# A change to a kernel

A Trainium2 kernel in raw Bass. Each change is traced through the code before it is run; then its result is given, and at the end why.

## The inputs

The reference program's inputs, by name, type and shape:

~~~text
L0_attn_hidden_states: float32 [4, 1024, 512]
L0_attn_Wq: float32 [512, 512]
L0_attn_Wk: float32 [512, 512]
L0_attn_Wv: float32 [512, 512]
L0_attn_Wo: float32 [512, 512]
L0_attn_bank_weights: float32 [16, 4]
L0_attn_memories: float32 [4, 16, 32, 32]
L0_attn_memory_norms: float32 [4, 16, 32]
L0_ffn_w_gate: float32 [512, 2048]
L0_ffn_w_up: float32 [512, 2048]
L0_ffn_w_down: float32 [2048, 512]
L0_c: float32 [4, 512]
L0_wmod: float32 [512, 3072]
~~~

## The kernel

This version passes the check below. Parts that the changes do not touch are left out, as marked.

~~~python
from contextlib import ExitStack
import concourse.bass as bass
from concourse import mybir
F32 = mybir.dt.float32
F32R = mybir.dt.float32r
BF16 = mybir.dt.bfloat16
U16 = mybir.dt.uint16
ALU = mybir.AluOpType
ACT = mybir.ActivationFunctionType
AX_X = mybir.AxisListType.X
P = 128
D = 512
T = 512
S = T // P
SLOTS = 2
K = D // P
B = 4
NB = 4
DH = 32
HG = P // DH
HALF = P // 2
PAIR = 2
J = 4
CH = 512
LN_EPS = 1e-5
NORM_EPS = 1e-6
X_RING = 3
WARM = 8
QUAD = P // DH
SA, CA, GA, SB, CB, GB = range(6)
def adaln_kernel(nc, x, wqT, woT, bank_w, mem_hd, norm_hd, w_gate, w_up, w_down, cT, wmod, out):
    tokens = x.shape[0]
    NT = tokens // T
    TB = NT // B
    hidden = w_gate.shape[1]
    CHUNKS = hidden // CH
    PASSES = CHUNKS // SLOTS
    NT2 = NT * PASSES
    x1_dram = nc.dram_tensor("x1_scratch", (tokens, D), F32, kind="Internal").ap()
    acc_dram = nc.dram_tensor("acc_scratch", (tokens, D), F32, kind="Internal").ap()
    bits_dram = nc.dram_tensor("xn2_bits_scratch", (NT, T, 2 * D), U16, kind="Internal").ap()
    gate_dram = nc.dram_tensor("gates_scratch", (2, B, D), F32, kind="Internal").ap()
    def tiled(dram):
        return dram.rearrange("(t p s) d -> t p s d", p=P, s=S)
    x_t, x1_t, acc_t, out_t = tiled(x), tiled(x1_dram), tiled(acc_dram), tiled(out)
    with ExitStack() as ctx:
        def sem(name):
            return ctx.enter_context(nc.semaphore(name))
        bank = [ctx.enter_context(nc.psum_tensor(f"bank{i}", [P, 512], F32)) for i in range(8)]
        w_raw = ctx.enter_context(nc.sbuf_tensor("w_raw", [P, K * CH], F32))
        mods = ctx.enter_context(nc.sbuf_tensor("mods", [P, 4, K, B], F32))
        gate_w, up_w, down_w = [None] * SLOTS, [None] * SLOTS, [None] * SLOTS
        gate_w[0] = [ctx.enter_context(nc.sbuf_tensor(f"gate_w0_{half}", [P, K, J, P], F32R)) for half in ("hi", "lo")]
        with ExitStack() as phase_a:
            def sba(name, shape, dt=F32):
                return phase_a.enter_context(nc.sbuf_tensor(name, shape, dt))
            wq_hi = sba("wq_hi", [P, K, D], F32R)
            wq_lo = sba("wq_lo", [P, K, D], F32R)
# ... lines 59 to 70 left out
            with ExitStack() as setup_only:
                wmod_sb = setup_only.enter_context(nc.sbuf_tensor("wmod_sb", [P, 2, K, D], F32))
# ... lines 73 to 96 left out
            gates = sba("gates", [P, 2, P])
            gate_sign = sba("gate_sign", [P, 2, P])
            mod_rows = gate_sign
            first_rows = gates
            ln_raw = sba("ln_raw", [P, 2, S, 6])
            ln_mv = sba("ln_mv", [P, 2, S, 2])
            eps_col = sba("eps_col", [P, 1])
            ln_sd = sba("ln_sd", [P, 2, S])
            ln_rstd = sba("ln_rstd", [P, 2, S])
            ln_shift = sba("ln_shift", [P, 2, S])
        def sbb(name, shape, dt=F32):
            return ctx.enter_context(nc.sbuf_tensor(name, shape, dt))
        def in_halves(name, shape):
            return [sbb(f"{name}_hi", shape, F32R), sbb(f"{name}_lo", shape, F32R)]
# ... lines 111 to 113 left out
        with ExitStack() as first_tile:
            bitsT_first = first_tile.enter_context(nc.sbuf_tensor("bitsT_first", [P, K, 2, T], U16))
# ... lines 116 to 130 left out
        over_x1_rest = over_x1[:, 1]
        gb_row = over_x1_rest[:, 0]
        bitsT = over_x1_rest[:, 1:3].bitcast(U16).rearrange("p k (h n) -> p k h n", h=2)
        up_w[1] = in_halves("up_w1", [P, K, J, P])
        down_w[0] = in_halves("down_w0", [P, J, D])
        down_w[1] = in_halves("down_w1", [P, J, D])
        small_in, norm_in, wq_in, wo_in = map(sem, ("small_in", "norm_in", "wq_in", "wo_in"))
        wmod_in = [sem(f"wmod_in{i}") for i in range(6)]
        x_in = [sem(f"x_in{i}") for i in range(X_RING)]
        gates_out, ga_in, x1_out, bits_out = map(sem, ("gates_out", "ga_in", "x1_out", "bits_out"))
        ident_zero, ident_ready, consts_ready, setup_dve = map(sem, (
            "ident_zero", "ident_ready", "consts_ready", "setup_dve"))
        silu_c_ready, mods_mm, rows_mm, rows_done, gates_mm, active_mm, mods_ready, gates_ready = map(sem, (
# ... lines 144 to 148 left out
        bn1_done, ag1_done, bn2_done, ag2_done = map(sem, ("bn1_done", "ag1_done", "bn2_done", "ag2_done"))
        sd_done, rstd_done, shift_done = (
            [sem(f"{name}{i + 1}") for i in range(2)] for name in ("sd_done", "rstd_done", "shift_done"))
# ... lines 152 to 155 left out
        norm_done, norm_rows_done, normT_done, clip_done, recip_done = map(sem, (
            "norm_done", "norm_rows_done", "normT_done", "clip_done", "recip_done"))
        banks_done, banks_r_done, half_sum_done, comb_done = map(sem, (
            "banks_done", "banks_r_done", "half_sum_done", "comb_done"))
        combT_done, combT_hi_done, combT_lo_done = map(sem, ("combT_done", "combT_hi_done", "combT_lo_done"))
        wo_done, attn_scaled_done, x1_done = map(sem, ("wo_done", "attn_scaled_done", "x1_done"))
        xn2_done, bits_done = map(sem, ("xn2_done", "bits_done"))
        w_in = [sem(f"w_in{i}") for i in range(3 * CHUNKS)]
        w_hi_done, w_lo_dve, w_lo_pool = map(sem, ("w_hi_done", "w_lo_dve", "w_lo_pool"))
        bits_in, bits_joined, h2_done, h2_hi_done, h2_lo_done = map(sem, (
            "bits_in", "bits_joined", "h2_done", "h2_hi_done", "h2_lo_done"))
        gate_done, up_done, silu_done, h_done, abs_done = map(sem, (
            "gate_done", "up_done", "silu_done", "h_done", "abs_done"))
# ... lines 169 to 177 left out
        def w_stage(c, m):
            return y if (c, m) == (1, 1) else w_raw[:].rearrange("p (a b) -> p a b", b=CH)
        def w_split_views(c, m):
            hi, lo = (gate_w, up_w, down_w)[m][c % SLOTS]
            raw = w_stage(c, m)
            if m < 2:
                raw = raw.rearrange("q k (j p) -> q k j p", j=J)
            return hi, lo, raw
        SPLITS = [(0, 0), (0, 1), (1, 0), (1, 1), (0, 2), (1, 2),
                  (2, 0), (2, 1), (3, 0), (3, 1), (2, 2), (3, 2)]
        RANK = {cm: i for i, cm in enumerate(SPLITS)}
        DVE_SPLITS = 4
# ... lines 190 to 194 left out
        LAST_ITEM = 2 * NT2 - 1
        LAST_HALVES = [slice(0, T // 2), slice(T // 2, T)]
        def place(t):
            return (t + 1) % X_RING
        @block.sync
        def _(sp):
# ... lines 201 to 203 left out
                def load_mod(block_, place_):
                    sp.dma_start(place_, wmod_k[:, block_]).then_inc(wmod_in[block_], 16)
# ... lines 206 to 231 left out
            def store_x1(t):
                sp.wait_ge(x1_done, 4 * t + 4)
                sp.dma_start(x1_t[t], x_ring[:, place(t)]).then_inc(x1_out, 16)
            def store_bits(t):
                sp.wait_ge(bits_done, 4 * t + 4)
                sp.dma_start(bits_dram[t].rearrange("(s p) c -> p s c", p=P), xn2_bits).then_inc(bits_out, 16)
            def load_bits(t2, half, tile=None):
                tile = t2 if tile is None else tile
                sp.dma_start(bitsT.rearrange("p k h n -> p (k h) n"), bits_dram[tile][:, half * D:(half + 1) * D],
                             transpose=True).then_inc(bits_in, 16)
            def load_w(cm):
                sp.dma_start(w_stage(*cm), w_dram(*cm)).then_inc(w_in[RANK[cm]], 16)
            for t in range(1, NT):
                if t == NT - 1:
                    sp.wait_ge(h1_lo_done, 4 * NT)
                    sp.dma_start(bitsT_first[:].rearrange("p k h n -> p (k h) n"), bits_dram[0],
                                 transpose=True).then_inc(bits_in, 16)
                store_x1(t - 1)
                if t + 2 < NT:
                    sp.wait_ge(xn2_done, 4 * t)
                    sp.wait_ge(x1_out, 16 * t)
                    sp.dma_start(x_ring[:, place(t + 2)], x_t[t + 2]).then_inc(x_in[place(t + 2)], 16)
                if t == 1:
                    sp.wait_ge(w_lo_dve, 1)
                    load_w((0, 1))
                if t == NT - 1:
                    sp.wait_ge(xn2_done, 4 * t)
                    sp.wait_ge(x1_out, 16 * t)
                    load_w((1, 1))
                    sp.wait_ge(w_lo_dve, 2)
                    load_w((1, 0))
                store_bits(t - 1)
            store_x1(NT - 1)
            sp.wait_ge(xn2_done, 4 * NT)
            sp.wait_ge(x1_out, 16 * NT)
            load_bits(1, 0)
            store_bits(NT - 1)
            sp.wait_ge(w_lo_dve, 3)
            load_w((0, 2))
            sp.wait_ge(w_lo_dve, 4)
            def load_y(src, tile):
                sp.dma_start(y, src[tile]).then_inc(y_in, 16)
                sp.dma_start(gb_row, gate_dram[1, tile // TB].partition_broadcast(P)).then_inc(y_in, 16)
            def store_y(dst, tile, t2):
                sp.wait_ge(y_done, 4 * t2 + 4)
                sp.dma_start(dst[tile], y).then_inc(y_out, 16)
                sp.wait_ge(y_out, 16 * (t2 + 1))
# ... lines 279 to 285 left out
            with sp.Fori(1, NT - 2) as t:
                sp.wait_ge(bits_joined, 4 * t + 6)
                load_bits(t + 1, 1)
                store_y(acc_t, t - 1, t - 1)
                load_y(x1_t, t)
                sp.wait_ge(bits_joined, 4 * t + 8)
                load_bits(t + 2, 0)
            t = NT - 2
            sp.wait_ge(bits_joined, 4 * t + 6)
            load_bits(t + 1, 1)
            store_y(acc_t, t - 1, t - 1)
            load_y(x1_t, t)
            sp.wait_ge(bits_joined, 4 * t + 8)
# ... lines 299 to 375 left out
            def tile(t, first=False, last=False):
                for s in range(S):
                    u = 4 * t + s
                    r = banks_r[s % 2][:].rearrange("p k n c -> p (k n c)").rearrange(
                        "p (b n c) -> p b n c", n=NB, c=HALF)
                    for i in range(2):
                        blocks = slice(i * K, (i + 1) * K)
                        pool.wait_ge(banks_r_done, 4 * u + 2 * i + 2)
                        nc.gpsimd.tensor_tensor(r[:, blocks, 0:2], r[:, blocks, 0:2], r[:, blocks, 2:4],
                                                ALU.add).then_inc(half_sum_done, 1)
                        pool.wait_ge(half_sum_done, 2 * u + i + 1)
                        if i == 0 and not (first and s == 0):
                            pool.wait_ge(combT_done, u)
                        ins = nc.gpsimd.tensor_tensor(combined[:].rearrange("p k (b c) -> p (k b) c", c=HALF)[:, blocks],
                                                      r[:, blocks, 0], r[:, blocks, 1], ALU.add)
                    ins.then_inc(comb_done, 1)
                    if last and s < 2:
                        h2_low(0, (s,))
                    if not last and s in (1, 2):
                        h1_low(t + 1, (2 * s - 2, 2 * s - 1))
                if not last:
                    sigma_low(t + 1)
# ... lines 398 to 406 left out
            def split_w(cm):
                hi, lo, raw = w_split_views(*cm)
                pool.wait_ge(w_hi_done, RANK[cm] + 1)
                for k in range(K):
                    ins = nc.gpsimd.tensor_tensor(lo[:, k], raw[:, k], hi[:, k].bitcast(F32), ALU.subtract)
                ins.then_inc(w_lo_pool, 1)
# ... lines 413 to 423 left out
            def tile_b(t2, last=False):
                hs_low(2 * t2 - 1)
                hs_low(2 * t2)
                if not last:
                    h2_low(t2 + 1)
# ... lines 429 to 454 left out
        def _(act):
# ... lines 456 to 458 left out
            def normalize(t, which, dst, done):
                act.wait_ge(shift_done[which], t + 1)
                for s in range(S):
                    nc.scalar.activation(dst[:, s], x_ring[:, place(t), s], ACT.Identity,
                                         bias=ln_shift[:, which, s:s + 1],
                                         scale=ln_rstd[:, which, s:s + 1]).then_inc(done, 1)
            def ln_sqrt(t, which):
                act.wait_ge((ag1_done, ag2_done)[which], 4 * t + 4)
                nc.scalar.activation(ln_sd[:, which], ln_mv[:, which, :, 1], ACT.Sqrt,
                                     bias=eps_col[:]).then_inc(sd_done[which], 1)
# ... lines 469 to 500 left out
            def split_bits(t, blocks):
                for s in blocks:
                    act.wait_ge(xn2_done, 4 * t + s + 1)
                    if s == 0:
                        act.wait_ge(bits_out, 16 * t)
                    words = xn2[:, s].bitcast(U16).rearrange("p (k d h) -> p k h d", k=K, h=2)
                    nc.scalar.activation(xn2_bits[:, s].rearrange("p (k h d) -> p k h d", k=K, h=2), words,
                                         ACT.Copy).then_inc(bits_done, 1)
            def sigma_exp(t, g, first=False):
                act.wait_ge(q_done, 4 * t + g + 1)
                if not (first and g < 2):
                    act.wait_ge(sigma_done, 4 * t + g - 1)
                nc.scalar.activation(exp_q[:, g % 2], bank[g][:], ACT.Relu, scale=-1.0).then_inc(neg_done, 1)
                act.wait_ge(neg_done, 4 * t + g + 1)
                nc.scalar.activation(exp_q[:, g % 2], exp_q[:, g % 2], ACT.Exp, scale=-1.0).then_inc(exp_done, 1)
            def sigma_high(t, g):
                act.wait_ge(sigma_done, 4 * t + g + 1)
                nc.scalar.activation(sigma_hi[:, g], sigma[:, g], ACT.Copy).then_inc(sigma_hi_done, 1)
            def sigma_all(t, first=False, between=lambda: None, before_high=lambda: None):
                sigma_exp(t, 0, first)
                between()
                sigma_exp(t, 1, first)
                sigma_high(t, 0)
                sigma_exp(t, 2)
                sigma_high(t, 1)
                before_high()
                sigma_exp(t, 3)
                sigma_high(t, 2)
                sigma_high(t, 3)
            def norm_copy(t):
                act.wait_ge(norm_done, 4 * t + 4)
                nc.scalar.activation(norm_rows[:], bank[7][:], ACT.Copy).then_inc(norm_rows_done, 1)
            def combT_high(u, par, warm=True):
                act.wait_ge(combT_done, u + 1)
                if warm:
                    act.wait_ge(wo_done, u - 1)
                nc.scalar.activation(combT_hi[par][:].rearrange("p k n -> p (k n)"), bank[4 + par][:],
                                     ACT.Copy).then_inc(combT_hi_done, 1)
            ln_sqrt(0, 0)
            normalize(0, 0, xn1, xn1_done)
# ... lines 541 to 544 left out
            def memories_high():
                act.wait_ge(mem_bd_ready, 1)
                nc.scalar.activation(mem_hi[:], xn2[:, :, 0:NB * HALF], ACT.Copy).then_inc(mem_hi_ready, 1)
            def wo_high():
                act.wait_ge(wo_in, 16)
                nc.scalar.activation(wo_hi[:], set_up_stage[:], ACT.Copy).then_inc(wo_hi_ready, 1)
            sigma_all(0, first=True, between=wo_high, before_high=memories_high)
            for i in range(2):
                act.wait_ge(gate_sign_done, i + 1)
                nc.scalar.activation(gates[:, i], bank[4 + i][:, 0:P], ACT.Abs, scale=2.0).then_inc(gate_abs_done, 1)
            def copy_row(i):
                act.wait_ge(gates_ready, 1)
                act.wait_ge(rows_mm, QUAD * (i + 3))
                nc.scalar.activation(mod_rows[:, i], bank[5 + 2 * i][:, 0:P], ACT.Copy).then_inc(rows_done, 1)
            def tile(t, first=False, last=False):
                for s in range(S):
                    u = 4 * t + s
                    def transposed():
                        if not (first and s == 0):
                            combT_high(u - 1, (s - 1) % 2, warm=not (first and s <= 2))
                    if s == 0:
                        norm_copy(t)
                        if not last:
                            ln_sqrt(t + 1, 0)
                            normalize(t + 1, 0, xn1, xn1_done)
                    if first and s in (1, 3):
                        copy_row(s // 2)
                    if s == 1:
                        if first or last:
                            transposed()
                        else:
                            h1_split(t + 1, before_last=transposed, part=0)
                    if s == 2:
                        if last:
                            transposed()
                        else:
                            h1_split(t + 1, before_last=transposed, part=None if first else 1)
                        if not first and not last:
                            ln_sqrt(t - 1, 1)
                            normalize(t - 1, 1, xn2, xn2_done)
                    if s == 3:
                        if not first and not last:
                            split_bits(t - 1, (0, 1))
                        transposed()
                        if last:
                            normalize(t - 1, 1, xn2, xn2_done)
                            split_bits(t - 1, (0, 1))
                    if last and s == 0:
                        for k in (0, 1):
                            join_h2(0, 0, k)
                            h2_high(0, (k,))
                    if last and s == 1:
                        split_w(SPLITS[1])
                    if last and s in (1, 2):
                        join_h2(0, 0, s + 1)
                        h2_high(0, (s + 1,))
                    if last and s == 2:
                        ln_sqrt(t - 1, 1)
                    if first and s == 3:
                        split_w(SPLITS[0])
                def h2_rest():
                    if not first:
                        split_bits(t - 1, (2, 3))
                if last:
                    h2_rest()
                else:
                    sigma_all(t + 1, between=h2_rest, before_high=lambda: combT_high(4 * t + 3, 1))
            def split_w(cm):
                hi, _, raw = w_split_views(*cm)
                act.wait_ge(w_in[RANK[cm]], 16)
                nc.scalar.activation(hi[:], raw, ACT.Copy).then_inc(w_hi_done, 1)
            def join_h2(t2, tile, k):
                is_first = isinstance(t2, int) and t2 == 0
                bits = bitsT_first[:, k] if is_first else bitsT[:, k % 2]
                if k == 0 and not is_first:
                    act.wait_ge(h2_lo_done, 4 * t2)
                act.wait_ge(bits_in, 32 * t2 + 16 * (k // 2) if not is_first else 16)
                nc.scalar.activation(h2_raw[:, k].bitcast(U16).rearrange("p (n h) -> p h n", h=2), bits,
                                     ACT.Copy).then_inc(bits_joined, 1)
                act.wait_ge(bits_joined, 4 * t2 + k + 1)
                b = tile // TB
                nc.scalar.activation(h2_raw[:, k], h2_raw[:, k], ACT.Identity, bias=mods[:, 2, k, bass.ds(b, 1)],
                                     scale=mods[:, 3, k, bass.ds(b, 1)]).then_inc(h2_done, 1)
            def h2_high(t2, blocks=range(K)):
                for k in blocks:
                    act.wait_ge(h2_done, 4 * t2 + k + 1)
                    nc.scalar.activation(h2_hi[:, k], h2_raw[:, k], ACT.Copy).then_inc(h2_hi_done, 1)
            tile(0, first=True)
            act.wait_ge(wa_lo, 1)
            act.wait_ge(mods_ready, 2)
            with act.Fori(1, NT - 1) as t:
                tile(t)
            tile(NT - 1, last=True)
            combT_high(4 * NT - 1, 1)
            def hs_high(n, first=False):
                if not first:
                    act.wait_ge(down_done, 4 * n)
                for j in range(J):
                    act.wait_ge(kept_done, 4 * n + j + 1)
                    nc.scalar.activation(hs_hi[:, j], h_abs[:, j], ACT.Copy).then_inc(hs_hi_done, 1)
            def hs_high_last(half):
                if half == 0:
                    act.wait_ge(up_done, 8 * NT2)
                toks = LAST_HALVES[half]
                for j in range(J):
                    act.wait_ge(kept_done, 4 * (LAST_ITEM + half) + j + 1)
                    nc.scalar.activation(h2_hi[:, j, toks], h_abs[:, j, toks], ACT.Copy).then_inc(hs_hi_done, 1)
            def silu(n, j, first=False):
                act.wait_ge(gate_done, 4 * n + j + 1)
                if not (first and j < 2):
                    act.wait_ge(h_done, 4 * n + j - 1)
                nc.scalar.activation(silu_g[:, j % 2], bank[2 * (j % 2)][:], ACT.Silu).then_inc(silu_done, 1)
            def absolute(n, cc, j, first=False):
                act.wait_ge(h_done, 4 * n + j + 1)
                if not first:
                    act.wait_ge(hs_lo_done, 4 * n - 4 + j + 1)
                nc.scalar.activation(h_abs[:, j], h_act[:, cc, j], ACT.Abs).then_inc(abs_done, 1)
            def item(n, cc, between={}, started=0):
                if started == 0:
                    silu(n, 0)
                for j in range(J):
                    if started <= j + 1 < J:
                        silu(n, j + 1)
                    absolute(n, cc, j)
                    if j in between:
                        between[j]()
            def tile_b(t2, tile=None, last=False):
                def join(k):
                    return lambda: join_h2(t2 + 1, tile, k)
                hs_high(2 * t2 - 1)
                item(2 * t2, 0, {} if last else {0: join(0), 1: join(1)})
                hs_high(2 * t2)
                item(2 * t2 + 1, 1, {} if last else {0: join(2), 1: join(3)})
                if not last:
                    act.wait_ge(up_done, 8 * t2 + 8)
                    h2_high(t2 + 1)
            last_tile = NT - 1
            silu(0, 0, first=True)
            ln_sqrt(last_tile, 1)
            silu(0, 1, first=True)
            normalize(last_tile, 1, xn2, xn2_done)
            split_w(SPLITS[2])
            absolute(0, 0, 0, first=True)
            split_bits(last_tile, (0, 1))
            silu(0, 2)
            absolute(0, 0, 1, first=True)
            split_bits(last_tile, (2, 3))
            act.wait_ge(x1_done, 4 * NT)
            split_w(SPLITS[3])
            silu(0, 3)
            absolute(0, 0, 2, first=True)
            absolute(0, 0, 3, first=True)
            silu(1, 0)
            act.wait_ge(bits_out, 16 * NT)
            split_w(SPLITS[4])
            silu(1, 1)
            join_h2(1, 1, 0)
            join_h2(1, 1, 1)
            hs_high(0, first=True)
            item(1, 1, {0: lambda: split_w(SPLITS[5]), 1: lambda: join_h2(1, 1, 2), 2: lambda: join_h2(1, 1, 3)},
                 started=2)
            act.wait_ge(up_done, 8)
            h2_high(1)
            with act.Fori(1, NT - 1) as t2:
                tile_b(t2, t2 + 1)
            t2 = NT - 1
            hs_high(2 * t2 - 1)
            item(2 * t2, 0, {0: lambda: join_h2(NT, 0, 0), 1: lambda: join_h2(NT, 0, 1)})
            act.wait_ge(up_done, 8 * t2 + 4)
            split_w(SPLITS[6])
            hs_high(2 * t2)
# ... lines 716 to 736 left out
        def _(dve):
# ... lines 738 to 742 left out
            def ln_stats(t, which, s, done):
                nc.vector.bn_stats(ln_raw[:, which, s], x_ring[:, place(t), s]).then_inc(done, 1)
            def ln_aggregate(t, which, ag):
                for s in range(S):
                    nc.vector.bn_aggr(ln_mv[:, which, s], ln_raw[:, which, s]).then_inc(ag, 1)
            def ln_scalars(t, which):
                dve.wait_ge(sd_done[which], t + 1)
                nc.vector.reciprocal(ln_rstd[:, which], ln_sd[:, which]).then_inc(rstd_done[which], 1)
                dve.wait_ge(rstd_done[which], t + 1)
                nc.vector.scalar_tensor_tensor(out=ln_shift[:, which], in0=ln_mv[:, which, :, 0], scalar=-1.0,
                                               in1=ln_rstd[:, which], op0=ALU.mult,
                                               op1=ALU.mult).then_inc(shift_done[which], 1)
            def h1_low(t, k):
                dve.wait_ge(h1_hi_done, 4 * t + k + 1)
# ... lines 757 to 847 left out
            def late_stats(tp, sp_, u):
                dve.wait_ge(x1_done, u + 1)
                ln_stats(tp, 1, sp_, bn2_done)
            def attn_rest(tp, sp_, u, between=lambda: None, stats=True):
                dve.wait_ge(wo_done, u + 1)
                b = tp // TB
                o = bank[4 + sp_ % 2]
                nc.vector.tensor_tensor(o[:], o[:], ga_all[:, b], ALU.mult
                                        ).then_inc(attn_scaled_done, 1)
                between()
                dve.wait_ge(attn_scaled_done, u + 1)
                xs = x_ring[:, place(tp), sp_]
                nc.vector.tensor_tensor(xs, o[:], xs, ALU.add).then_inc(x1_done, 1)
                if stats:
                    late_stats(tp, sp_, u)
            def combT_low(u, par):
                dve.wait_ge(combT_hi_done, u + 1)
                nc.vector.tensor_tensor(combT_lo[par][:].rearrange("p k n -> p (k n)"), bank[4 + par][:],
                                        combT_hi[par][:].rearrange("p k n -> p (k n)").bitcast(F32),
                                        ALU.subtract).then_inc(combT_lo_done, 1)
            def split_w_low(cm):
                hi, lo, raw = w_split_views(*cm)
                dve.wait_ge(w_hi_done, RANK[cm] + 1)
                nc.vector.tensor_tensor(lo[:], raw, hi[:].bitcast(F32), ALU.subtract).then_inc(w_lo_dve, 1)
            def invert_norms(t, part):
                subs = (slice(0, 1), slice(1, S))[part]
                inv = inv_norm[:, subs]
                dve.wait_ge(normT_done, 4 * t + 4)
                if t > 0:
                    dve.wait_ge(banks_r_done, 4 * (4 * (t - 1) + subs.stop))
                found = bank[6][:].rearrange("p (s g c) -> p s g c", s=S, g=K)[:, subs, :, 0:NB * HG]
                nc.vector.tensor_scalar(inv, found, NORM_EPS, None, ALU.max).then_inc(clip_done, 1)
                dve.wait_ge(clip_done, 2 * t + part + 1)
                nc.vector.reciprocal(inv, inv).then_inc(recip_done, 1)
            def scale_banks(u, s, first=False, between=lambda: None):
                if not (first and s < 2):
                    dve.wait_ge(comb_done, u - 1)
                dve.wait_ge(recip_done, 2 * (u // S) + min(u % S, 1) + 1)
                scaled = banks_r[s % 2][:].rearrange("p k n c -> p (k n c)").rearrange(
                    "p (g i b a e) -> p g i b a e", g=2, i=2, b=PAIR, e=DH)
                r = inv_norm[:, u % S].rearrange("p (g i) (b a) -> p g i b a", g=2, b=PAIR)
                for g in range(K):
                    dve.wait_ge(banks_done, 4 * u + g + 1)
                    nc.vector.tensor_tensor(
                        scaled[:, g // 2, :, g % 2],
                        bank[g][:].rearrange("p (i a e) -> p i a e", i=2, e=DH),
                        r[:, g // 2, :, g % 2].unsqueeze(3).broadcast_to([P, 2, NB * PAIR, DH]),
                        ALU.mult).then_inc(banks_r_done, 1)
                    if g == 0:
                        between()
            def tile(t, x_wait=None, first=False, last=False):
                u = 4 * t
                def stats(*subtiles):
                    for s in subtiles:
                        ln_stats(t + 1, 0, s, bn1_done)
                def next_scalars():
                    if not last:
                        ln_scalars(t + 1, 0)
                if first:
# ... lines 907 to 922 left out
                    sigma_of(t, 3)
                    ln_aggregate(t + 1, 0, ag1_done)
                if not first:
                    attn_rest(t - 1, 2, u - 2, stats=False)
                    invert_norms(t, 0)
                    scale_banks(u, 0, between=next_scalars)
                    late_stats(t - 1, 2, u - 2)
                invert_norms(t, 1)
                if first:
                    next_scalars()
                scale_banks(u + 1, 1, first)
                if first:
                    combT_low(u, 0)
                else:
                    combT_low(u, 0)
                    attn_rest(t - 1, 3, u - 1, stats=False)
                scale_banks(u + 2, 0, first)
                if not first:
                    late_stats(t - 1, 3, u - 1)
                    dve.wait_ge(bn2_done, 4 * t)
                    ln_aggregate(t - 1, 1, ag2_done)
                combT_low(u + 1, 1)
                if first:
                    dve.wait_ge(ga_in, 16 * B)
                attn_rest(t, 0, u, stats=False)
                if not first and not last:
                    ln_scalars(t - 1, 1)
                scale_banks(u + 3, 1, first)
                if last:
                    ln_scalars(t - 1, 1)
                    dve.wait_ge(h2_lo_done, 2)
                    for k in (2, 3):
                        dve.wait_ge(h2_hi_done, k + 1)
                        nc.vector.tensor_tensor(h2_lo[:, k], h2_raw[:, k], h2_hi[:, k].bitcast(F32),
                                                ALU.subtract).then_inc(h2_lo_done, 1)
                late_stats(t, 0, u)
                attn_rest(t, 1, u + 1, between=lambda: combT_low(u + 2, 0))
                if first:
                    dve.wait_ge(mods_mm, 2)
                    nc.vector.tensor_copy(mods[:, 2], mm2[:, 0])
                    nc.vector.tensor_scalar(mods[:, 3], mm2[:, 1], 1.0, None, ALU.add).then_inc(mods_ready, 1)
                    split_w_low(SPLITS[0])
            for t in range(NT):
                tile(t, lambda: dve.wait_ge(x_in[place(t + 1)], 16 * ((t + 1) // X_RING + 1)),
                     first=t == 0, last=t == NT - 1)
            def hidden_act(n, cc, j):
                dve.wait_ge(silu_done, 4 * n + j + 1)
                dve.wait_ge(up_done, 4 * n + j + 1)
                nc.vector.tensor_tensor(h_act[:, cc, j], bank[2 * (j % 2) + 1][:], silu_g[:, j % 2],
                                        ALU.mult).then_inc(h_done, 1)
            MASK_STEPS = 10
            def sparsify(n, cc, between=lambda: None, toks=slice(0, T), half=0):
                tl = toks.stop - toks.start
                def step(ins):
                    ins.then_inc(mask_step, 1)
                def done(i):
                    dve.wait_ge(mask_step, MASK_STEPS * (n + half) + i)
                even, odd = h_abs[:, 0:J:2, toks], h_abs[:, 1:J:2, toks]
                hi_, lo_, firsts = pair_hi[:, :, toks], pair_lo[:, :, toks], first_wins[:, :, toks]
                both, one, kept = both_of[:, :, toks], one_each[:, :, toks], keep[:, :, toks]
                dve.wait_ge(abs_done, 4 * n + 4)
                step(nc.vector.tensor_tensor(hi_, even, odd, ALU.max))
                step(nc.vector.tensor_tensor(lo_, even, odd, ALU.min))
                step(nc.vector.tensor_tensor(firsts, even, odd, ALU.is_ge))
                done(2)
                step(nc.vector.tensor_tensor(both[:, 0], lo_[:, 0], hi_[:, 1], ALU.is_ge))
                step(nc.vector.tensor_tensor(both[:, 1], lo_[:, 1], hi_[:, 0], ALU.is_gt))
                between()
                done(5)
                step(nc.vector.tensor_tensor(one[:, 0], both[:, 0], both[:, 1], ALU.is_equal))
                done(6)
                step(nc.vector.tensor_tensor(firsts, firsts, one.broadcast_to([P, 2, tl]), ALU.mult))
                done(7)
                step(nc.vector.tensor_tensor(kept[:, 0:J:2], both, firsts, ALU.add))
                step(nc.vector.tensor_tensor(kept[:, 1], both[:, 1], firsts[:, 0], ALU.is_equal))
                step(nc.vector.tensor_tensor(kept[:, 3], both[:, 0], firsts[:, 1], ALU.is_equal))
                done(10)
                for j in range(J):
                    nc.vector.tensor_tensor(h_abs[:, j, toks], kept[:, j], h_act[:, cc, j, toks],
                                            ALU.mult).then_inc(kept_done, 1)
            def add_ffn(t2):
                dve.wait_ge(y_in, 32 * (t2 + 1))
                for s in range(S):
                    dve.wait_ge(down_done, 4 * (2 * t2 + 1) + s + 1)
                    nc.vector.tensor_tensor(bank[4 + s][:], bank[4 + s][:], gb_row,
                                            ALU.mult).then_inc(y_scaled, 1)
                    dve.wait_ge(y_scaled, 4 * t2 + s + 1)
                    nc.vector.tensor_tensor(y[:, s], bank[4 + s][:], y[:, s], ALU.add).then_inc(y_done, 1)
            def tile_b(t2, last=False):
                for cc in range(SLOTS):
                    n = 2 * t2 + cc
                    for j in range(J):
                        hidden_act(n, cc, j)
                        if cc == 1 and j == 1:
                            add_ffn(t2 - 1)
                    if last and cc == 1:
                        for half in range(2):
                            sparsify(n, cc, toks=LAST_HALVES[half], half=half)
                    else:
                        sparsify(n, cc)
            split_w_low(SPLITS[1])
            attn_rest(NT - 1, 2, 4 * NT - 2)
            combT_low(4 * NT - 1, 1)
            hidden_act(0, 0, 0)
            attn_rest(NT - 1, 3, 4 * NT - 1)
            dve.wait_ge(bn2_done, 4 * NT)
            ln_aggregate(NT - 1, 1, ag2_done)
            ln_scalars(NT - 1, 1)
            hidden_act(0, 0, 1)
            split_w_low(SPLITS[2])
            hidden_act(0, 0, 2)
            split_w_low(SPLITS[3])
            hidden_act(0, 0, 3)
            sparsify(0, 0, between=lambda: hidden_act(1, 1, 0))
            for j in range(1, J):
                hidden_act(1, 1, j)
            sparsify(1, 1)
            with dve.Fori(1, NT2 - 1) as t2:
                tile_b(t2)
            tile_b(NT2 - 1, last=True)
            add_ffn(NT2 - 1)
        @block.tensor
        def _(pe):
            def mm3(out_, stat, mov, start, stop):
# ... lines 1047 to 1071 left out
            def t1(t, k):
# ... lines 1073 to 1076 left out
                ln_transpose(xn1, t, k, t1_done)
            def q_block(t, g, first=False):
                if not first:
                    pe.wait_ge(banks_r_done, 4 * (4 * t - 1) + g + 1)
# ... lines 1081 to 1245 left out
            def tile_b(t2, pass_, prev_pass):
                gate_up(t2, 0, 2 * pass_)
                down(t2 - 1, 1, 2 * prev_pass + 1)
                gate_up(t2, 1, 2 * pass_ + 1)
                down(t2, 0, 2 * pass_)
# ... lines 1251 to 1268 left out
_INS = ["x", "wqT", "woT", "bank_w", "mem_hd", "norm_hd", "w_gate", "w_up", "w_down", "cT", "wmod"]
def kernel(**inputs):
# ... lines 1271 to 1294 left out
    for name in _INS:
        v = _np.ascontiguousarray(laid[name])
        arrays[f"in_{name}_dram"] = v
        args.append(nc.dram_tensor(f"in_{name}_dram", v.shape, _mybir.dt.from_np(v.dtype), kind="ExternalInput").ap())
    out = nc.dram_tensor("out_dram", (b * s, d), _mybir.dt.float32, kind="ExternalOutput").ap()
# ... lines 1300 to 1303 left out
~~~

## The check

Each version is built for the chip and then run in the instruction-level simulator with its race detector on. The run must end, and the outputs must be finite and agree with the reference within bounds. A version can fail by a data race, a semaphore race, a deadlock, NaN or inf, wrong values, a read of memory that it has not written, or a refusal by the build. The simulator fills memory that was never written with NaN and refuses most reads of bytes that still belong to an earlier tile.

## Change 1, to the kernel above

~~~diff
--- before.py
+++ after.py
@@ -28,6 +28,7 @@
 WARM = 8
 QUAD = P // DH
 SA, CA, GA, SB, CB, GB = range(6)
+EARLY = 3
 def adaln_kernel(nc, x, wqT, woT, bank_w, mem_hd, norm_hd, w_gate, w_up, w_down, cT, wmod, out):
     tokens = x.shape[0]
     NT = tokens // T
@@ -49,6 +50,7 @@
         bank = [ctx.enter_context(nc.psum_tensor(f"bank{i}", [P, 512], F32)) for i in range(8)]
         w_raw = ctx.enter_context(nc.sbuf_tensor("w_raw", [P, K * CH], F32))
         mods = ctx.enter_context(nc.sbuf_tensor("mods", [P, 4, K, B], F32))
+        eps_col = ctx.enter_context(nc.sbuf_tensor("eps_col", [P, 1], F32))
         gate_w, up_w, down_w = [None] * SLOTS, [None] * SLOTS, [None] * SLOTS
         gate_w[0] = [ctx.enter_context(nc.sbuf_tensor(f"gate_w0_{half}", [P, K, J, P], F32R)) for half in ("hi", "lo")]
         with ExitStack() as phase_a:
@@ -100,7 +102,6 @@
             first_rows = gates
             ln_raw = sba("ln_raw", [P, 2, S, 6])
             ln_mv = sba("ln_mv", [P, 2, S, 2])
-            eps_col = sba("eps_col", [P, 1])
             ln_sd = sba("ln_sd", [P, 2, S])
             ln_rstd = sba("ln_rstd", [P, 2, S])
             ln_shift = sba("ln_shift", [P, 2, S])
@@ -134,6 +135,14 @@
         up_w[1] = in_halves("up_w1", [P, K, J, P])
         down_w[0] = in_halves("down_w0", [P, J, D])
         down_w[1] = in_halves("down_w1", [P, J, D])
+        late_x1 = sbb("late_x1", [P, D])
+        late_raw = sbb("late_raw", [P, 6])
+        late_mv = sbb("late_mv", [P, 2])
+        late_sd = sbb("late_sd", [P, 1])
+        late_rstd = sbb("late_rstd", [P, 1])
+        late_shift = sbb("late_shift", [P, 1])
+        late_pad = sbb("late_pad", [P, 1])
+        late_bits = over_x1_rest[:, 3].bitcast(U16)
         small_in, norm_in, wq_in, wo_in = map(sem, ("small_in", "norm_in", "wq_in", "wo_in"))
         wmod_in = [sem(f"wmod_in{i}") for i in range(6)]
         x_in = [sem(f"x_in{i}") for i in range(X_RING)]
@@ -159,7 +168,7 @@
             "banks_done", "banks_r_done", "half_sum_done", "comb_done"))
         combT_done, combT_hi_done, combT_lo_done = map(sem, ("combT_done", "combT_hi_done", "combT_lo_done"))
         wo_done, attn_scaled_done, x1_done = map(sem, ("wo_done", "attn_scaled_done", "x1_done"))
-        xn2_done, bits_done = map(sem, ("xn2_done", "bits_done"))
+        xn2_done, bits_done, late_in = map(sem, ("xn2_done", "bits_done", "late_in"))
         w_in = [sem(f"w_in{i}") for i in range(3 * CHUNKS)]
         w_hi_done, w_lo_dve, w_lo_pool = map(sem, ("w_hi_done", "w_lo_dve", "w_lo_pool"))
         bits_in, bits_joined, h2_done, h2_hi_done, h2_lo_done = map(sem, (
@@ -235,8 +244,10 @@
             def store_bits(t):
                 sp.wait_ge(bits_done, 4 * t + 4)
                 sp.dma_start(bits_dram[t].rearrange("(s p) c -> p s c", p=P), xn2_bits).then_inc(bits_out, 16)
-            def load_bits(t2, half, tile=None):
+            def load_bits(t2, half, tile=None, late=False):
                 tile = t2 if tile is None else tile
+                if late:
+                    sp.wait_ge(bits_out, 16 * (EARLY + 4 * (tile - EARLY + 1)))
                 sp.dma_start(bitsT.rearrange("p k h n -> p (k h) n"), bits_dram[tile][:, half * D:(half + 1) * D],
                              transpose=True).then_inc(bits_in, 16)
             def load_w(cm):
@@ -248,24 +259,24 @@
                                  transpose=True).then_inc(bits_in, 16)
                 store_x1(t - 1)
                 if t + 2 < NT:
-                    sp.wait_ge(xn2_done, 4 * t)
+                    if t <= EARLY:
+                        sp.wait_ge(xn2_done, 4 * t)
                     sp.wait_ge(x1_out, 16 * t)
                     sp.dma_start(x_ring[:, place(t + 2)], x_t[t + 2]).then_inc(x_in[place(t + 2)], 16)
                 if t == 1:
                     sp.wait_ge(w_lo_dve, 1)
                     load_w((0, 1))
                 if t == NT - 1:
-                    sp.wait_ge(xn2_done, 4 * t)
                     sp.wait_ge(x1_out, 16 * t)
                     load_w((1, 1))
                     sp.wait_ge(w_lo_dve, 2)
                     load_w((1, 0))
-                store_bits(t - 1)
+                if t <= EARLY:
+                    store_bits(t - 1)
             store_x1(NT - 1)
-            sp.wait_ge(xn2_done, 4 * NT)
             sp.wait_ge(x1_out, 16 * NT)
+            sp.wait_ge(bits_out, 16 * EARLY)
             load_bits(1, 0)
-            store_bits(NT - 1)
             sp.wait_ge(w_lo_dve, 3)
             load_w((0, 2))
             sp.wait_ge(w_lo_dve, 4)
@@ -289,7 +300,7 @@
                 store_y(acc_t, t - 1, t - 1)
                 load_y(x1_t, t)
                 sp.wait_ge(bits_joined, 4 * t + 8)
-                load_bits(t + 2, 0)
+                load_bits(t + 2, 0, late=True)
             t = NT - 2
             sp.wait_ge(bits_joined, 4 * t + 6)
             load_bits(t + 1, 1)
@@ -556,7 +567,7 @@
                 act.wait_ge(gates_ready, 1)
                 act.wait_ge(rows_mm, QUAD * (i + 3))
                 nc.scalar.activation(mod_rows[:, i], bank[5 + 2 * i][:, 0:P], ACT.Copy).then_inc(rows_done, 1)
-            def tile(t, first=False, last=False):
+            def tile(t, first=False, last=False, norm2=False):
                 for s in range(S):
                     u = 4 * t + s
                     def transposed():
@@ -579,16 +590,13 @@
                             transposed()
                         else:
                             h1_split(t + 1, before_last=transposed, part=None if first else 1)
-                        if not first and not last:
+                        if norm2:
                             ln_sqrt(t - 1, 1)
                             normalize(t - 1, 1, xn2, xn2_done)
                     if s == 3:
-                        if not first and not last:
+                        if norm2:
                             split_bits(t - 1, (0, 1))
                         transposed()
-                        if last:
-                            normalize(t - 1, 1, xn2, xn2_done)
-                            split_bits(t - 1, (0, 1))
                     if last and s == 0:
                         for k in (0, 1):
                             join_h2(0, 0, k)
@@ -603,11 +611,9 @@
                     if first and s == 3:
                         split_w(SPLITS[0])
                 def h2_rest():
-                    if not first:
+                    if norm2:
                         split_bits(t - 1, (2, 3))
-                if last:
-                    h2_rest()
-                else:
+                if not last:
                     sigma_all(t + 1, between=h2_rest, before_high=lambda: combT_high(4 * t + 3, 1))
             def split_w(cm):
                 hi, _, raw = w_split_views(*cm)
@@ -632,7 +638,9 @@
             tile(0, first=True)
             act.wait_ge(wa_lo, 1)
             act.wait_ge(mods_ready, 2)
-            with act.Fori(1, NT - 1) as t:
+            with act.Fori(1, EARLY + 1) as t:
+                tile(t, norm2=True)
+            with act.Fori(EARLY + 1, NT - 1) as t:
                 tile(t)
             tile(NT - 1, last=True)
             combT_high(4 * NT - 1, 1)
@@ -668,34 +676,65 @@
                     absolute(n, cc, j)
                     if j in between:
                         between[j]()
-            def tile_b(t2, tile=None, last=False):
+            def late_load(tile, s):
+                act.wait_ge(bits_done, 4 * tile + s)
+                nc.scalar.dma_start(late_x1[:], x1_t[tile, :, s]).then_inc(late_in, 16)
+            def late_root(tile, s):
+                act.wait_ge(ag2_done, 4 * tile + s + 1)
+                nc.scalar.activation(late_sd[:], late_mv[:, 1:2], ACT.Sqrt, bias=eps_col[:]).then_inc(sd_done[1], 1)
+            def late_split(tile, s):
+                index = 4 * tile + s - 3 * EARLY
+                act.wait_ge(shift_done[1], index + 1)
+                nc.scalar.activation(late_x1[:], late_x1[:], ACT.Identity, bias=late_shift[:],
+                                     scale=late_rstd[:]).then_inc(xn2_done, 1)
+                act.wait_ge(xn2_done, 4 * tile + s + 1)
+                act.wait_ge(bits_out, 16 * index)
+                words = late_x1[:].bitcast(U16).rearrange("p (k d h) -> p k h d", k=K, h=2)
+                nc.scalar.activation(late_bits.rearrange("p (k h d) -> p k h d", k=K, h=2), words,
+                                     ACT.Copy).then_inc(bits_done, 1)
+                act.wait_ge(bits_done, 4 * tile + s + 1)
+                nc.scalar.dma_start(bits_dram[tile][s * P:(s + 1) * P], late_bits).then_inc(bits_out, 16)
+                if s < S - 1:
+                    late_load(tile, s + 1)
+            def tile_b(t2, tile=None, last=False, late=False):
                 def join(k):
                     return lambda: join_h2(t2 + 1, tile, k)
+                def between(cc):
+                    if last:
+                        return {}
+                    if not late:
+                        return {0: join(2 * cc), 1: join(2 * cc + 1)}
+                    def join_and_root():
+                        join_h2(t2 + 1, tile, 2 * cc + 1)
+                        late_root(t2 + 2, 2 * cc)
+                    return {0: join(2 * cc), 1: join_and_root, 2: lambda: late_split(t2 + 2, 2 * cc),
+                            3: lambda: late_root(t2 + 2, 2 * cc + 1)}
+                if late:
+                    late_load(t2 + 2, 0)
                 hs_high(2 * t2 - 1)
-                item(2 * t2, 0, {} if last else {0: join(0), 1: join(1)})
+                item(2 * t2, 0, between(0))
+                if late:
+                    late_split(t2 + 2, 1)
                 hs_high(2 * t2)
-                item(2 * t2 + 1, 1, {} if last else {0: join(2), 1: join(3)})
+                item(2 * t2 + 1, 1, between(1))
+                if late:
+                    late_split(t2 + 2, 3)
                 if not last:
                     act.wait_ge(up_done, 8 * t2 + 8)
                     h2_high(t2 + 1)
-            last_tile = NT - 1
             silu(0, 0, first=True)
-            ln_sqrt(last_tile, 1)
             silu(0, 1, first=True)
-            normalize(last_tile, 1, xn2, xn2_done)
             split_w(SPLITS[2])
             absolute(0, 0, 0, first=True)
-            split_bits(last_tile, (0, 1))
             silu(0, 2)
             absolute(0, 0, 1, first=True)
-            split_bits(last_tile, (2, 3))
             act.wait_ge(x1_done, 4 * NT)
             split_w(SPLITS[3])
             silu(0, 3)
             absolute(0, 0, 2, first=True)
             absolute(0, 0, 3, first=True)
             silu(1, 0)
-            act.wait_ge(bits_out, 16 * NT)
+            act.wait_ge(bits_out, 16 * EARLY)
             split_w(SPLITS[4])
             silu(1, 1)
             join_h2(1, 1, 0)
@@ -705,8 +744,10 @@
                  started=2)
             act.wait_ge(up_done, 8)
             h2_high(1)
-            with act.Fori(1, NT - 1) as t2:
-                tile_b(t2, t2 + 1)
+            act.wait_ge(x1_out, 16 * NT)
+            with act.Fori(EARLY - 2, NT - 2) as t2:
+                tile_b(t2, t2 + 1, late=True)
+            tile_b(NT - 2, NT - 1)
             t2 = NT - 1
             hs_high(2 * t2 - 1)
             item(2 * t2, 0, {0: lambda: join_h2(NT, 0, 0), 1: lambda: join_h2(NT, 0, 1)})
@@ -897,6 +938,7 @@
                         between()
             def tile(t, x_wait=None, first=False, last=False):
                 u = 4 * t
+                norm2 = 1 <= t <= EARLY
                 def stats(*subtiles):
                     for s in subtiles:
                         ln_stats(t + 1, 0, s, bn1_done)
@@ -926,7 +968,8 @@
                     attn_rest(t - 1, 2, u - 2, stats=False)
                     invert_norms(t, 0)
                     scale_banks(u, 0, between=next_scalars)
-                    late_stats(t - 1, 2, u - 2)
+                    if norm2:
+                        late_stats(t - 1, 2, u - 2)
                 invert_norms(t, 1)
                 if first:
                     next_scalars()
@@ -937,7 +980,7 @@
                     combT_low(u, 0)
                     attn_rest(t - 1, 3, u - 1, stats=False)
                 scale_banks(u + 2, 0, first)
-                if not first:
+                if norm2:
                     late_stats(t - 1, 3, u - 1)
                     dve.wait_ge(bn2_done, 4 * t)
                     ln_aggregate(t - 1, 1, ag2_done)
@@ -945,18 +988,18 @@
                 if first:
                     dve.wait_ge(ga_in, 16 * B)
                 attn_rest(t, 0, u, stats=False)
-                if not first and not last:
+                if norm2:
                     ln_scalars(t - 1, 1)
                 scale_banks(u + 3, 1, first)
                 if last:
-                    ln_scalars(t - 1, 1)
                     dve.wait_ge(h2_lo_done, 2)
                     for k in (2, 3):
                         dve.wait_ge(h2_hi_done, k + 1)
                         nc.vector.tensor_tensor(h2_lo[:, k], h2_raw[:, k], h2_hi[:, k].bitcast(F32),
                                                 ALU.subtract).then_inc(h2_lo_done, 1)
-                late_stats(t, 0, u)
-                attn_rest(t, 1, u + 1, between=lambda: combT_low(u + 2, 0))
+                if t < EARLY:
+                    late_stats(t, 0, u)
+                attn_rest(t, 1, u + 1, between=lambda: combT_low(u + 2, 0), stats=t < EARLY)
                 if first:
                     dve.wait_ge(mods_mm, 2)
                     nc.vector.tensor_copy(mods[:, 2], mm2[:, 0])
@@ -1008,11 +1051,30 @@
                                             ALU.mult).then_inc(y_scaled, 1)
                     dve.wait_ge(y_scaled, 4 * t2 + s + 1)
                     nc.vector.tensor_tensor(y[:, s], bank[4 + s][:], y[:, s], ALU.add).then_inc(y_done, 1)
-            def tile_b(t2, last=False):
+            def late_norm(tile, s):
+                dve.wait_ge(late_in, 16 * (4 * (tile - EARLY) + s + 1))
+                nc.vector.bn_stats(late_raw[:], late_x1[:]).then_inc(bn2_done, 1)
+                dve.wait_ge(bn2_done, 4 * tile + s + 1)
+                nc.vector.memset(late_pad[:], 0.0)
+                nc.vector.bn_aggr(late_mv[:], late_raw[:]).then_inc(ag2_done, 1)
+            def late_scalars(tile, s):
+                index = 4 * tile + s - 3 * EARLY
+                dve.wait_ge(sd_done[1], index + 1)
+                nc.vector.reciprocal(late_rstd[:], late_sd[:]).then_inc(rstd_done[1], 1)
+                dve.wait_ge(rstd_done[1], index + 1)
+                nc.vector.scalar_tensor_tensor(out=late_shift[:], in0=late_mv[:, 0:1], scalar=-1.0, in1=late_rstd[:],
+                                               op0=ALU.mult, op1=ALU.mult).then_inc(shift_done[1], 1)
+            def tile_b(t2, last=False, late=False):
                 for cc in range(SLOTS):
                     n = 2 * t2 + cc
                     for j in range(J):
                         hidden_act(n, cc, j)
+                        if late and j == 0:
+                            late_norm(t2 + 2, 2 * cc)
+                        if late and j == 2:
+                            late_scalars(t2 + 2, 2 * cc)
+                        if late and j == 3:
+                            late_norm(t2 + 2, 2 * cc + 1)
                         if cc == 1 and j == 1:
                             add_ffn(t2 - 1)
                     if last and cc == 1:
@@ -1020,14 +1082,13 @@
                             sparsify(n, cc, toks=LAST_HALVES[half], half=half)
                     else:
                         sparsify(n, cc)
+                        if late:
+                            late_scalars(t2 + 2, 2 * cc + 1)
             split_w_low(SPLITS[1])
-            attn_rest(NT - 1, 2, 4 * NT - 2)
+            attn_rest(NT - 1, 2, 4 * NT - 2, stats=False)
             combT_low(4 * NT - 1, 1)
             hidden_act(0, 0, 0)
-            attn_rest(NT - 1, 3, 4 * NT - 1)
-            dve.wait_ge(bn2_done, 4 * NT)
-            ln_aggregate(NT - 1, 1, ag2_done)
-            ln_scalars(NT - 1, 1)
+            attn_rest(NT - 1, 3, 4 * NT - 1, stats=False)
             hidden_act(0, 0, 1)
             split_w_low(SPLITS[2])
             hidden_act(0, 0, 2)
@@ -1037,7 +1098,9 @@
             for j in range(1, J):
                 hidden_act(1, 1, j)
             sparsify(1, 1)
-            with dve.Fori(1, NT2 - 1) as t2:
+            with dve.Fori(EARLY - 2, NT - 2) as t2:
+                tile_b(t2, late=True)
+            with dve.Fori(NT - 2, NT2 - 1) as t2:
                 tile_b(t2)
             tile_b(NT2 - 1, last=True)
             add_ffn(NT2 - 1)
~~~

### Trace

1. The diff, in order.
 - `EARLY = 3` is added. `eps_col` moves from `phase_a` to `ctx`.
 - New SBUF: `late_x1` [P,512], `late_raw`, `late_mv`, `late_sd`, `late_rstd`, `late_shift`, `late_pad`. `late_bits` is a view of `over_x1_rest[:, 3]`. New semaphore `late_in`.
 - sp: `load_bits(late=True)` waits on `bits_out`; the `xn2_done` waits stay only for t<=EARLY; `store_bits` runs only for t=1..3; the wait before `load_bits(1, 0)` is now `bits_out` 48.
 - act phase A: `norm2` gates `ln_sqrt`, `normalize` and `split_bits`; the last tile loses `normalize` and `split_bits`; the Fori is split at EARLY+1.
 - act phase B: `late_load`, `late_root`, `late_split` are added; the last-tile norm is dropped.
 - dve phase A: second-norm statistics only for tiles 0..2. dve phase B: `late_norm`, `late_scalars`; the Fori is split.

2. Early counts on dve. `late_stats(t, 0)` and `(t, 1)` run for t=0,1,2, and `(t-1, 2)` and `(t-1, 3)` for t=1,2,3. So `bn2_done` reaches 12, and `ag2_done` reaches 12 after `ln_aggregate(t - 1, 1, ag2_done)` at t=1,2,3. `ln_scalars(t - 1, 1)` runs three times, so `rstd_done[1]` and `shift_done[1]` reach 3. These are the bases the late code assumes: for tile 3, s=0, index = 12+0-9 = 3 and `bn2_done` is awaited at 13. The counts agree.

3. x_ring reuse without `xn2_done`. At sp t=4, `place(6)` = `place(3)` is overwritten after `x1_out` 64, so tile 3 has been stored. Does a norm still read tile 3 there? dve has `t < EARLY` false at t=3 and `norm2` false at t=4; act has `norm2` false at t=4. No reader remains, so the removal is sound by `sp.wait_ge(x1_out, 16 * t)`.

4. `bitsT_first` reads `bits_dram[0]` at sp t=NT-1 with only `h1_lo_done` 4*NT awaited. Is store 0 complete? `split_bits(2, ...)` on act waited for `bits_out` 32 long before the last h1 work on act, which precedes that count. Closed by `act.wait_ge(bits_out, 16 * t)`.

5. Late data path, tile 3. `late_load(3,0)` waits for `bits_done` 12, and act waited for `x1_out` 16*NT first, so the DRAM rows are written. `late_norm` waits for `late_in` 16, the full count of the only DMA in flight. The Trainium skill's DMA page says only the full 16 means landed and warns about two DMAs sharing one semaphore; here the next load is issued after the split, which follows `shift_done`, which follows `late_in`. `bn_aggr` reads `late_raw` after `bn2_done` 13. `late_root` reads `late_mv` after `ag2_done` 13. `late_scalars` waits for `sd_done[1]` 4. The chain is ordered.

6. `late_bits` is 512 fp32 words seen as 1024 U16, matching a `bits_dram` row of 2*D. Before each rewrite, `act.wait_ge(bits_out, 16 * index)` is 48 for tile 3 s=0, then 64. The sp load of tile 3 waits for 16*(3+4)=112, all four stores. The definition of `over_x1` is left out; `bitsT` uses slots 1:3 and `gb_row` slot 0, so no printed overlap appears. The space total cannot be formed.

7. Phase B interleaving, t2=1. act `late_root(3,0)` comes after `absolute(.., 1)`; dve `late_norm(3,0)` follows `hidden_act` 0, so it needs nothing later. act `late_split(3,0)` follows silu 3 and `absolute` 2; dve `late_scalars` sits after `hidden_act` 2. dve `late_norm(3,1)` after `hidden_act` 3 needs the load issued at the end of `late_split(3,0)`. `late_split(3,1)` needs `late_scalars` after `sparsify`, whose `abs_done` is supplied by the finished item. No cycle inside this part.

8. Which waits went with the removed act blocks in phase A? In `tile`, three second-norm places served the last tile: `if last and s == 2: ln_sqrt(t - 1, 1)`, the `normalize`/`split_bits` pair under s == 3, and `h2_rest()`. The diff removes the second and third. The first hunk there covers old lines 579 to 594, ending at `join_h2(0, 0, k)`; the next begins at 603 with `if first and s == 3:`. The offset is +8 after the first (590-579=11, minus 3) and +8 at the second (611-603). So nothing between changed, and these lines remain:
 `if last and s == 2:`
 `ln_sqrt(t - 1, 1)`.

9. Run it: t = NT-1. `ln_sqrt(NT-2, 1)` does `act.wait_ge(ag2_done, 4 * (NT-2) + 4)`, that is 4*NT-4. The printed places use `place(NT-2)` for `y` and `place(NT-1)` for the bits, which fits NT=16; the wait is then 60. By step 2 phase A supplies 12.

10. Can dve supply the rest meanwhile? The further increments come from `late_norm`, first in dve `tile_b(1)`, which waits for `late_in` 16. `late_in` rises only through `nc.scalar.dma_start(late_x1[:], ...)` in `late_load`, which is later in act's own stream than the blocked wait. dve also needs act for `combT_hi_done` of the last tile and for `silu_done`. So act waits for dve and dve for act.

11. Would a small NT escape? With NT=4 the wait is 12 and passes, but act's last tile has `norm2=False` while its Fori up to EARLY+1=4 also runs t=3, so that size breaks the program in another way. For any NT above 4 the wait exceeds 12. The surviving `sd_done[1]` increment would also shift the late indices by one, but it is never reached.

12. Ranking. The late path, ring reuse and DRAM ordering all close. The leftover `ln_sqrt(t - 1, 1)` in the last phase A tile asks for 4*NT-4 on `ag2_done`, which stands at 12 and can rise only after act moves on. That is certain on every schedule and comes before any late code, so a hang is forecast.

Verdict before the run: it deadlocks (chance of passing: 3 in 100).

### Result

The version deadlocked.

~~~text
DeadlockException: Deadlock detected!
simulate(): machine quiescent with 48 timeline(s) still parked — deadlock:
  core 0 I-122: parked on SemWait { wait: SyncWait { sync_type: semaphore, id: 193, ant_name: Some("w_lo_dve"), wait_mode: sem_ge_imm, wait_value: Some(2), wait_reg: None }, receive_overhead_ns: 0 }
  core 0 I-1426: parked on SemWait { wait: SyncWait { sync_type: semaphore, id: 144, ant_name: Some("ag2_done"), wait_mode: sem_ge_imm, wait_value: Some(28), wait_reg: None }, receive_overhead_ns: 8 }
  core 0 I-3313: parked on SemWait { wait: SyncWait { sync_type: semaphore, id: 172, ant_name: Some("combT_hi_done"), wait_mode: sem_ge_imm, wait_value: Some(31), wait_reg: None }, receive_overhead_ns: 7 }
  core 0 I-4885: parked on SemWait { wait: SyncWait { sync_type: semaphore, id: 173, ant_name: Some("combT_lo_done"), wait_mode: sem_ge_imm, wait_value: Some(31), wait_reg: None }, receive_overhead_ns: 29 }
[cut]
~~~

## Trying a fix

Steps 8 to 10 found it. I-1426 waits for `ag2_done` 28, which is 4*NT-4 with NT=8, not 16; phase A supplies 12. I-3313, at `combT_hi_done` 31, is dve's `combT_low(u + 2, 0)`, starved by act. The message is cut. The leftover last-tile `ln_sqrt` must go.

~~~diff
--- before.py
+++ after.py
@@ -607,6 +607,4 @@
                         join_h2(0, 0, s + 1)
                         h2_high(0, (s + 1,))
-                    if last and s == 2:
-                        ln_sqrt(t - 1, 1)
                     if first and s == 3:
                         split_w(SPLITS[0])
~~~

Without the leftover root, act reaches `combT_high` for the last tile, and `sd_done[1]` enters phase B at 3, as the late index assumes. Tiles 3 to 7 match the five late iterations. The risk is a hidden fault: `split_w(SPLITS[2])` lost the `ag2_done` and `shift_done` waits before it, and the late tensors may lie over phase A bytes whose readers are not awaited. The printed counts agree, so a pass is somewhat likelier than not. Chance of passing: 60 in 100.

The patched version passed the check.

The pass confirms that the leftover root was the only fault the check meets; the patched version was not run on a chip. The patch cures it and gives up nothing. The printed code shows no other place to mend. "act reaches `combT_high` for the last tile" is loose to the point of error: indices 28 and 29 had already run, and 30 was the one held back. The overlap risk over phase A bytes was a guess at left-out allocations.

## Why change 1 failed

The rule comes from the code: a wait needs increments that do not themselves depend on it. Before the change this call was safe, because VectorE aggregated the second-last tile during the last one, before the `combT_low(u + 2, 0)` that needs ScalarE to move on. Nothing late uses the leftover square root. A chip running these same waits would hang too (not run).

The trace in hindsight. The forecast of the trace was right. Step 8 decided it by using the hunk headers to show that the call survived; steps 2 and 10 supplied the count and the circular dependency. Step 9 erred in "fits NT=16; the wait is then 60": the check ran with NT = 8. Its "The printed places use `place(NT-2)` for `y`" rested on left-out lines, a guess. Step 11 had made the finding independent of that size for any NT above 4. The failed run never reached the late path of steps 5 to 7; the patched version passed the check with it, which says nothing of the chip.

To carry over. When a producer is restricted to fewer loop trips, list every consumer of its semaphore, including special last-trip branches the diff leaves untouched, and compare each wait value with the new total reachable before it.
